# GAT edge loop: destination logits summed over their three bf16 parts in PSUM, read directly by the vector engine, with renumbered `s_z` counts

A Trainium2 kernel in raw Bass, reviewed for correctness before it was run.

## The reference

~~~python
import numpy as np
import jax
import jax.numpy as jnp
def _softmax(x, axis=-1):
    return jax.nn.softmax(x, axis=axis)
def _gelu(x):
    return jax.nn.gelu(x, approximate=True)
def _silu(x):
    return jax.nn.silu(x)
def _sigmoid(x):
    return jax.nn.sigmoid(x)
def _layernorm(x, axis=-1, eps=1e-05):
    m = jnp.mean(x, axis=axis, keepdims=True)
    v = jnp.var(x, axis=axis, keepdims=True)
    return (x - m) / jnp.sqrt(v + eps)
def _scatter_add(tgt, idx, src, axis=0):
    return tgt.at[idx].add(src)
def _segment_sum(src, seg, n):
    return jax.ops.segment_sum(src, seg, n)
kernel_name = 'mk_gnn_resnorm_d2_gnn_r8_7e2000'
def setup_inputs(seed: int=0):
    np.random.seed(seed)
    _w = jnp.asarray
    def _rec_inputs():
        import jax
        import jax.numpy as jnp
        _gk = jax.random.key(seed)
        x = -0.0003713 + 1 * jax.random.normal(jax.random.fold_in(_gk, 1), (12500, 256), jnp.float32)
        src = jax.random.randint(jax.random.fold_in(_gk, 2), (200000,), 0, 12500, jnp.int32)
        dst = jax.random.randint(jax.random.fold_in(_gk, 3), (200000,), 0, 12500, jnp.int32)
        _o = jnp.argsort(dst, stable=True)
        src = src[_o]
        dst = dst[_o]
        edge_attr_4 = 0.000126197 + 0.999763 * jax.random.normal(jax.random.fold_in(_gk, 11), (200000, 4), jnp.float32)
        edge_attr_8 = jax.random.uniform(jax.random.fold_in(_gk, 12), (200000, 8), jnp.float32, 0.0, 1)
        return (x, src, dst, edge_attr_4, edge_attr_8)
    x, src, dst, edge_attr_4, edge_attr_8 = _rec_inputs()
    def _L0_gnn_setup():
        import jax, jax.numpy as jnp
        import numpy as np
        N_NODES = 6250
        N_EDGES = 100000
        IN_DIM = 256
        HEADS = 4
        OUT_DIM = 64
        NEG_SLOPE = 0.2
        EPS = 1e-16
        key = jax.random.key(seed)
        ks = jax.random.split(key, 6)
        x = jax.random.normal(ks[0], (N_NODES, IN_DIM), dtype=jnp.float32)
        edge_index = jax.random.randint(ks[1], (2, N_EDGES), 0, N_NODES, dtype=jnp.int64)
        W = jax.random.normal(ks[2], (IN_DIM, HEADS * OUT_DIM), dtype=jnp.float32) * 0.05
        att_src = jax.random.normal(ks[3], (HEADS, OUT_DIM), dtype=jnp.float32) * 0.05
        att_dst = jax.random.normal(ks[4], (HEADS, OUT_DIM), dtype=jnp.float32) * 0.05
        bias = jnp.zeros((HEADS * OUT_DIM,), dtype=jnp.float32)
        skip_W = jax.random.normal(ks[5], (IN_DIM, HEADS * OUT_DIM), dtype=jnp.float32) * 0.05
        return {'x': x, 'edge_index': edge_index, 'W': W, 'att_src': att_src, 'att_dst': att_dst, 'bias': bias, 'skip_W': skip_W}
    _L0_gnn_all = _L0_gnn_setup()
    _L0_gnn_in = {k: v for k, v in _L0_gnn_all.items() if k in ('W', 'att_src', 'att_dst', 'bias', 'skip_W')}
    del _L0_gnn_all
    def _L1_gnn_setup():
        import jax, jax.numpy as jnp
        import numpy as np
        N_NODES = 2500
        N_EDGES = 40000
        MUL = 64
        NUM_BASIS = 8
        INV_SQRT3 = 0.5773502691896258
        EPS = 1e-05
        key = jax.random.key(seed)
        k = jax.random.split(key, 16)
        return {'node_hiddens': jax.random.normal(k[0], (N_NODES, 4 * MUL), dtype=jnp.float32), 'edge_attr': jax.random.uniform(k[1], (N_EDGES, NUM_BASIS), dtype=jnp.float32), 'edge_sh': jax.random.normal(k[2], (N_EDGES, 4), dtype=jnp.float32), 'w1_s': jax.random.normal(k[3], (MUL, MUL), dtype=jnp.float32), 'w1_v': jax.random.normal(k[4], (MUL, MUL), dtype=jnp.float32), 'wsc_s': jax.random.normal(k[5], (MUL, MUL), dtype=jnp.float32), 'wsc_v': jax.random.normal(k[6], (MUL, MUL), dtype=jnp.float32), 'w2_s': jax.random.normal(k[7], (2 * MUL, MUL), dtype=jnp.float32), 'w2_v': jax.random.normal(k[8], (2 * MUL, MUL), dtype=jnp.float32), 'fc_w1': jax.random.normal(k[9], (NUM_BASIS, 64), dtype=jnp.float32), 'fc_w2': jax.random.normal(k[10], (64, 64), dtype=jnp.float32), 'fc_w3': jax.random.normal(k[11], (64, 4 * MUL), dtype=jnp.float32), 'g_s': jnp.ones((MUL,), dtype=jnp.float32), 'g_v': jnp.ones((MUL,), dtype=jnp.float32), 'edge_index': jax.random.randint(k[12], (2, N_EDGES), 0, N_NODES)}
    _L1_gnn_all = _L1_gnn_setup()
    _L1_gnn_in = {k: v for k, v in _L1_gnn_all.items() if k in ('w1_s', 'w1_v', 'wsc_s', 'wsc_v', 'w2_s', 'w2_v', 'fc_w1', 'fc_w2', 'fc_w3', 'g_s', 'g_v')}
    del _L1_gnn_all
    return {'x': x, 'src': src, 'dst': dst, 'edge_attr_4': edge_attr_4, 'edge_attr_8': edge_attr_8, 'L0_gnn_W': _L0_gnn_in['W'], 'L0_gnn_att_src': _L0_gnn_in['att_src'], 'L0_gnn_att_dst': _L0_gnn_in['att_dst'], 'L0_gnn_bias': _L0_gnn_in['bias'], 'L0_gnn_skip_W': _L0_gnn_in['skip_W'], 'L1_gnn_w1_s': _L1_gnn_in['w1_s'], 'L1_gnn_w1_v': _L1_gnn_in['w1_v'], 'L1_gnn_wsc_s': _L1_gnn_in['wsc_s'], 'L1_gnn_wsc_v': _L1_gnn_in['wsc_v'], 'L1_gnn_w2_s': _L1_gnn_in['w2_s'], 'L1_gnn_w2_v': _L1_gnn_in['w2_v'], 'L1_gnn_fc_w1': _L1_gnn_in['fc_w1'], 'L1_gnn_fc_w2': _L1_gnn_in['fc_w2'], 'L1_gnn_fc_w3': _L1_gnn_in['fc_w3'], 'L1_gnn_g_s': _L1_gnn_in['g_s'], 'L1_gnn_g_v': _L1_gnn_in['g_v']}
def reference(x, src, dst, edge_attr_4, edge_attr_8, L0_gnn_W, L0_gnn_att_src, L0_gnn_att_dst, L0_gnn_bias, L0_gnn_skip_W, L1_gnn_w1_s, L1_gnn_w1_v, L1_gnn_wsc_s, L1_gnn_wsc_v, L1_gnn_w2_s, L1_gnn_w2_v, L1_gnn_fc_w1, L1_gnn_fc_w2, L1_gnn_fc_w3, L1_gnn_g_s, L1_gnn_g_v):
    import jax
    import jax.numpy as jnp
    def _L0_gnn_ref(x, edge_index, W, att_src, att_dst, bias, skip_W):
        import jax, jax.numpy as jnp
        import numpy as np
        N_NODES = 6250
        N_EDGES = 100000
        IN_DIM = 256
        HEADS = 4
        OUT_DIM = 64
        NEG_SLOPE = 0.2
        EPS = 1e-16
        N = x.shape[0]
        H, C = att_src.shape
        loops = jnp.arange(N, dtype=edge_index.dtype)
        src = jnp.concatenate([edge_index[0], loops])
        dst = jnp.concatenate([edge_index[1], loops])
        h = (x @ W).reshape(N, H, C)
        a_src = jnp.einsum('nhc,hc->nh', h, att_src)
        a_dst = jnp.einsum('nhc,hc->nh', h, att_dst)
        e = a_src[src] + a_dst[dst]
        e = jnp.where(e > 0, e, NEG_SLOPE * e)
        e_max = jax.ops.segment_max(e, dst, num_segments=N)
        alpha = jnp.exp(e - e_max[dst])
        denom = jax.ops.segment_sum(alpha, dst, num_segments=N)
        alpha = alpha / (denom[dst] + EPS)
        msg = h[src] * alpha[:, :, None]
        agg = jax.ops.segment_sum(msg, dst, num_segments=N)
        out = agg.reshape(N, H * C) + bias
        out = out + x @ skip_W
        out = jax.nn.elu(out)
        return out
    def _L1_gnn_ref(node_hiddens, edge_attr, edge_sh, w1_s, w1_v, wsc_s, wsc_v, w2_s, w2_v, fc_w1, fc_w2, fc_w3, g_s, g_v, edge_index):
        import jax, jax.numpy as jnp
        import numpy as np
        N_NODES = 2500
        N_EDGES = 40000
        MUL = 64
        NUM_BASIS = 8
        INV_SQRT3 = 0.5773502691896258
        EPS = 1e-05
        N = node_hiddens.shape[0]
        xs = node_hiddens[:, :MUL]
        xv = node_hiddens[:, MUL:].reshape(N, MUL, 3)
        h = jax.nn.silu(edge_attr @ fc_w1 * (1.0 / np.sqrt(float(NUM_BASIS))))
        h = jax.nn.silu(h @ fc_w2 * (1.0 / np.sqrt(64.0)))
        w = h @ fc_w3 * (1.0 / np.sqrt(64.0))
        wA, wB, wC, wD = jnp.split(w, 4, axis=1)
        inv = 1.0 / np.sqrt(float(MUL))
        sc_s = xs @ wsc_s * inv
        sc_v = jnp.einsum('nud,uv->nvd', xv, wsc_v) * inv
        ys = xs @ w1_s * inv
        yv = jnp.einsum('nud,uv->nvd', xv, w1_v) * inv
        src = edge_index[0]
        dst = edge_index[1]
        es = ys[dst]
        ev = yv[dst]
        sh0 = edge_sh[:, :1]
        sh1 = edge_sh[:, 1:]
        m0a = wA * es * sh0
        m0b = wD * jnp.einsum('eud,ed->eu', ev, sh1) * INV_SQRT3
        m1a = wB[:, :, None] * es[:, :, None] * sh1[:, None, :]
        m1b = wC[:, :, None] * ev * sh0[:, :, None]
        mid_s = jnp.concatenate([m0a, m0b], axis=1)
        mid_v = jnp.concatenate([m1a, m1b], axis=1)
        ns = jax.ops.segment_sum(mid_s, src, num_segments=N)
        nv = jax.ops.segment_sum(mid_v, src, num_segments=N)
        deg = jax.ops.segment_sum(jnp.ones((src.shape[0],), node_hiddens.dtype), src, num_segments=N)
        dn = jax.lax.rsqrt(jnp.maximum(deg, 1.0))
        ns = ns * dn[:, None]
        nv = nv * dn[:, None, None]
        inv2 = 1.0 / np.sqrt(2.0 * MUL)
        os_ = ns @ w2_s * inv2 + sc_s
        ov = jnp.einsum('nud,uv->nvd', nv, w2_v) * inv2 + sc_v
        os_ = os_ * jax.lax.rsqrt(jnp.mean(os_ * os_, axis=1, keepdims=True) + EPS) * g_s
        rms_v = jax.lax.rsqrt(jnp.mean(ov * ov, axis=(1, 2))[:, None, None] + EPS)
        ov = ov * rms_v * g_v[None, :, None]
        return jnp.concatenate([os_, ov.reshape(N, 3 * MUL)], axis=1)
    edge_index = jnp.stack([src, dst])
    x = _layernorm(x + _L0_gnn_ref(x, edge_index, L0_gnn_W, L0_gnn_att_src, L0_gnn_att_dst, L0_gnn_bias, L0_gnn_skip_W), axis=-1)
    x = _layernorm(x + _L1_gnn_ref(x, edge_attr_8, edge_attr_4, L1_gnn_w1_s, L1_gnn_w1_v, L1_gnn_wsc_s, L1_gnn_wsc_v, L1_gnn_w2_s, L1_gnn_w2_v, L1_gnn_fc_w1, L1_gnn_fc_w2, L1_gnn_fc_w3, L1_gnn_g_s, L1_gnn_g_v, edge_index), axis=-1)
    return x
_drawn_inputs = setup_inputs
def setup_inputs(seed=0):
    import zlib
    import numpy as np
    out = dict(_drawn_inputs(seed))
    spreads = {'L0_gnn_bias': (0.0, 0.1), 'L1_gnn_g_s': (1.0, 0.2), 'L1_gnn_g_v': (1.0, 0.2)}
    factors = {}
    for name, (base, spread) in spreads.items():
        noise = np.random.default_rng([zlib.crc32(name.encode()), seed]).standard_normal(out[name].shape)
        drawn = base * np.exp(spread * noise) if base else spread * noise
        out[name] = jnp.asarray(drawn.astype(out[name].dtype))
    for name, factor in factors.items():
        out[name] = (out[name] * factor).astype(out[name].dtype)
    return out
~~~

## The kernel before

This version passed the check below.

Parts that the change does not touch are left out, as marked.

~~~python
from contextlib import ExitStack
import numpy as np
import concourse.bass as bass
from concourse import mybir
F32 = mybir.dt.float32
BF16 = mybir.dt.bfloat16
I32 = mybir.dt.int32
ALU = mybir.AluOpType
ACT = mybir.ActivationFunctionType
AX = mybir.AxisListType
RMAX = bass.bass_isa.ReduceOp.max
ds = bass.ds
P = 128
NO_NODE = 1 << 20
GROUP = 4
PAIR = 2
CHUNK = 7
TURN = 4
def sizes(n_nodes, n_edges):
    nb = -(-n_nodes // (P * 2 * CHUNK)) * 2 * CHUNK
    ew = -(-n_edges // P)
    t = -(-(ew + nb - 1) // P) * P
# ... lines 23 to 41 left out
def kernel_body(nc, x, xT, edges_sd, window_ends, ea8, ea4, W, WT, att_src, att_dst, bias, skip_W,
                                w1_s, w1_v, wsc_s, wsc_v, w2_s, w2_v, fc_w1, fc_w2, fc_w3, g_s, g_v, out,
                                n_nodes, n_edges):
    NB, NP, EW, T = sizes(n_nodes, n_edges)
    D = x.shape[1]
    H, C = att_src.shape
    MUL = w1_s.shape[0]
    NBAS = fc_w1.shape[0]
    HW = D + H
    WR = D + 4
    OR = D + 1
    NG, NU, NC = T // GROUP, T // PAIR, T // P
    NQ = -(-NC // 4)
    SLOPE, EPS = 0.2, 1e-5
# ... lines 56 to 58 left out
    def dram(name, shape, dt):
        return nc.dram_tensor(name, shape, dt).ap()
# ... lines 61 to 66 left out
    ZERO = -(-(NP + P) // (NG * 32))
    part = [dram(f"part{k}", [NG * 32 * ZERO, OR], F32) for k in range(GROUP)]
    with ExitStack() as ctx:
        def sb(name, shape, dt=F32):
            return ctx.enter_context(nc.sbuf_tensor(name, shape, dt))
        def sem(name):
            return ctx.enter_context(nc.semaphore(name))
        def sems(prefix, names):
            return [sem(f"{prefix}_{n}") for n in names.split()]
        PS = ctx.enter_context(nc.psum_tensor("PS", [P, 8, 512], F32))
# ... lines 77 to 99 left out
        lt = sb("lt", [P, NB, 2 * H])
        ac3 = sb("ac3", [P, NB, 3, 2 * H], BF16)
        pself = sb("pself", [P, NB, H])
        rden = sb("rden", [P, NB, H])
# ... lines 104 to 113 left out
        BIG = max(NB * HW, 2 * EW + 2 * T + 4 * NC * P)
        big = sb("big", [P, BIG])
        acc = big[:, 0:NB * HW].rearrange("p (b d) -> p b d", d=HW)
        ARENA = 11400
        arena = sb("arena", [P, ARENA])
# ... lines 119 to 121 left out
            used[0] = at + n
            assert used[0] <= ARENA
            return arena[:, at:at + n]
        TABLES = 2 * EW + 2 * T + 4 * NC * P
        ends = big[0:NB, 0:2 * EW].rearrange("p (s w) -> p s w", s=2)
        iota_t = big[:, 2 * EW:2 * EW + T]
        stepm = big[0:NB, 2 * EW + T:2 * EW + 2 * T]
        at = 2 * EW + 2 * T
        sd_in = big[:, at:at + 2 * NC * P].bitcast(I32).rearrange("p (c w e) -> p c w e", c=NC, w=2)
        sd_f = big[:, at + 2 * NC * P:at + 4 * NC * P].rearrange("p (c w e) -> p c w e", c=NC, w=2)
        sd_parts = big[:, at:at + NC * P].bitcast(BF16).rearrange("p (c w e) -> p c w e", c=NC, w=2)
        x_in = cut(4 * CHUNK * P, True).rearrange("p (s k n) -> p s k n", s=2, k=2)
        sd_dst = big[:, at + NC * P:at + 2 * NC * P].rearrange("p (c e) -> p c e", c=NC)
        sd_row = cut(4 * CHUNK * P + NC * P, True)[:, 4 * CHUNK * P:].rearrange("p (c e) -> p c e", c=NC)
        h_out = cut(2 * CHUNK * HW).rearrange("p (s k d) -> p s k d", s=2, k=CHUNK)
        bounds = sb("bounds", [P, 2])
        cnt = sb("cnt", [P, 8])
        two = sb("two", [P, 33])
        b128 = sb("b128", [P, NC])
        tile_col = sb("tile_col", [P, NC])
        wcol = sb("wcol", [P, NC], I32)
        hg = cut(TURN * GROUP * HW, True).rearrange("p (s k d) -> p s k d", s=TURN, k=GROUP)
        oh = cut(TURN * GROUP * P).rearrange("p (s k n) -> p s k n", s=TURN, k=GROUP)
        ots = cut(GROUP * P).bitcast(BF16).rearrange("p (s k e) -> p s k e", s=2, k=GROUP)
        wst = cut(2 * GROUP * WR).rearrange("p (s k d) -> p s k d", s=2, k=GROUP)
        eat, t1, t2, h1, h2 = (cut(2 * 2 * P).rearrange("p (s e) -> p s e", s=2) for _ in range(5))
        otp = PS[:, 0, 0:GROUP * P // 2].bitcast(BF16).rearrange("p (k e) -> p k e", k=GROUP)
        sidx = sb("sidx", [P, TURN, GROUP], I32)
        za = sb("za", [P, 2, GROUP, H])
        ad = sb("ad", [P, 2, GROUP, 2 * H])
        zb = sb("zb", [P, 2, GROUP, H])
        sh = sb("sh", [P, TURN, GROUP, 4])
        b_h = cut(TURN * D, True).rearrange("p (s d) -> p s d", s=TURN)
        b_x = cut(TURN * D).rearrange("p (s d) -> p s d", s=TURN)
        b_xT = cut(TURN * 2 * P).rearrange("p (s k n) -> p s k n", s=TURN, k=2)
        b_v = cut(TURN * D).rearrange("p (s d) -> p s d", s=TURN)
        b_e = cut(TURN * D).rearrange("p (s d) -> p s d", s=TURN)
        b_x1 = cut(TURN * 2 * D).rearrange("p (s d) -> p s d", s=TURN)
        b_x1T = cut(2 * 2 * P).rearrange("p (s k n) -> p s k n", s=2, k=2)
        stat = sb("stat", [P, TURN, 6])
        mv = sb("mv", [P, TURN, 4])
        wt = cut(TURN * PAIR * WR, True).rearrange("p (s k d) -> p s k d", s=TURN, k=PAIR)
        c_ot = cut(2 * PAIR * P // 2).bitcast(BF16).rearrange("p (s k e) -> p s k e", s=2, k=PAIR)
        c_otf = cut(2 * PAIR * P).rearrange("p (s k e) -> p s k e", s=2, k=PAIR)
        mid = cut(2 * PAIR * 2 * D).rearrange("p (s k c u) -> p s k c u", s=2, k=PAIR, c=8)
        midT = cut(2 * PAIR * 4 * P).rearrange("p (s k c e) -> p s k c e", s=2, k=PAIR, c=4)
        oT_sb = cut(4 * P).rearrange("p (j e) -> p j e", j=4)
        o_sb = cut(2 * PAIR * OR).rearrange("p (s k d) -> p s k d", s=2, k=PAIR)
        same = cut(TURN * PAIR * P).rearrange("p (s k e) -> p s k e", s=TURN, k=PAIR)
        o_cmb = cut(GROUP * OR).rearrange("p (k d) -> p k d", k=GROUP)
        evs = cut(PAIR * 3 * MUL).rearrange("p (k d u) -> p k d u", k=PAIR, d=3)
        evt = cut(PAIR * MUL).rearrange("p (k u) -> p k u", k=PAIR)
        c_row = sb("c_row", [P, 2, PAIR], I32)
        c_src = sb("c_src", [P, TURN, PAIR])
        c_parts = sb("c_parts", [2, TURN, PAIR * P], BF16)
        c_cnt = sb("c_cnt", [P, TURN, PAIR])
        c_d = sb("c_d", [P, TURN, PAIR])
        c_idx = sb("c_idx", [P, TURN, PAIR], I32)
        d_p = cut(TURN * GROUP * OR, True).rearrange("p (s k d) -> p s k d", s=TURN, k=GROUP)
        d_x = cut(TURN * 2 * D).rearrange("p (s d) -> p s d", s=TURN)
        d_o = cut(TURN * D).rearrange("p (s d) -> p s d", s=TURN)
# ... lines 183 to 187 left out
        m_buf = d_out[:, :, :].rearrange("p s d -> p (s d)")
        m_row = m_buf[:, 0:HW]
        m_val = m_buf[:, HW:HW + H * P].rearrange("p (h e) -> p h e", h=H)
        m_out = m_buf[:, HW + H * P:HW + (H + 1) * P]
        m_idx = sb("m_idx", [P, 1], I32)
        m_dst = sb("m_dst", [P, 1])
# ... lines 194 to 200 left out
        s_hps, s_hev, s_sdin, s_sdf, s_sdst, s_sdp, s_sdT, s_amax, s_gmax, s_lg, s_self, s_acc0, s_dl = sems(
            "s", "hps hev sdin sdf sdst sdp sdT amax gmax lg self acc0 dl")
        (s_idx, s_oh, s_otp, s_ots, s_ad, s_z, s_p, s_msg, s_agg, s_acc, s_f1, s_t1, s_h1, s_f2, s_t2, s_h2, s_f3,
         s_wev) = sems("a", "idx oh otp ots ad z p msg agg acc f1 t1 h1 f2 t2 h2 f3 wev")
        slots = "0 1 2 3"
        s_hg, s_otst, s_ea, s_sh, s_wst = (sems(f"a_{n}", slots) for n in ("hg", "otst", "ea", "sh", "wst"))
        (s_rden, s_bt, s_bsum, s_bskip, s_bv, s_bm, s_be, s_belu, s_bs, s_bmv, s_brstd, s_bx1, s_bxp, s_bxT, s_by,
         s_bout) = sems("b", "rden t sum skip v m e elu s mv rstd x1 xp xT y out")
# ... lines 209 to 217 left out
        TAB_WINDOWS, TAB_STEPS = 5, 8
        T_BANK = (3, 1)
        SD_PARTS = 7
        LG_PARTS, LG_SELF = 10, 13
        HUGE, RANGE = 1e30, 60.0
        N_W_ATT = 2 + 2 * H
        N_W = 2 + 8 + 2 + 2 * 6 + 4 + 1
        NCH = NB // CHUNK
# ... lines 226 to 236 left out
        def _(sp):
# ... lines 238 to 250 left out
            def load_x(c, s, before):
                wait(sp, s_hps, before)
                sp.dma_start(x_in[:, s, :, :], xv[:, :, ds(c * (CHUNK * P), CHUNK * P)]).then_inc(s_xin[s], 16)
            for c in range(2):
                load_x(c, c, 0)
# ... lines 256 to 282 left out
            def step_a(g, s, there):
# ... lines 284 to 286 left out
                if there(g):
# ... lines 288 to 290 left out
                    wait(sp, s_wev, 6 * (g - 3))
                    sp.dma_start(sh[:, s, :, :], ea4[:, ds(g * GROUP, GROUP), :]).then_inc(s_sh[s], 16)
                n = (s + 1) % TURN
                if there(g + 1):
# ... lines 295 to 309 left out
            def step_b(b, s, there):
                n = (s + 3) % TURN
                if there(b + 3):
# ... lines 313 to 317 left out
                    sp.dma_start(b_x[:, n, :], one(xb, b + 3)).then_inc(s_bin[n], 16)
                    sp.dma_start(b_xT[:, n, :, :], xv[:, :, ds((b + 3) * P, P)]).then_inc(s_bin[n], 16)
                m = (s - 3) % TURN
                if there(b - 3):
# ... lines 322 to 330 left out
            def step_c(u, s, there):
                if there(u + 4):
# ... lines 333 to 337 left out
                    sp.dma_start(c_parts[:, s, :].rearrange("w (k e) -> w k e", k=PAIR),
                                 src_tab[ds((u + 4) * PAIR, PAIR), :, :].rearrange("k w e -> w k e")).then_inc(s_cin[s], 16)
                n = (s + 3) % TURN
                if there(u + 3):
# ... lines 342 to 362 left out
        def _(pool):
# ... lines 364 to 431 left out
            def step_c(u, s, there):
# ... lines 433 to 440 left out
                if there(u):
                    wait_apart(pool, s_cix, 3 * (u + 1))
                    for k in range(PAIR):
# ... lines 444 to 446 left out
                        pool.indirect_dma_start(part[q], bass.IndirectOffsetOnAxis(ap=c_idx[:, s, k:k + 1], axis=0),
                                                o_cmb[:, q, :], None, compute_op=ALU.add).then_inc(s_add[q], 16)
            steps(pool, NU, 6, 0, step_c)
            ob = out.rearrange("(b p) d -> b p d", p=P)
# ... lines 451 to 466 left out
        def _(act):
# ... lines 468 to 470 left out
            def evacuate_h(c, s, stored):
                wait_apart(act, s_hst[s], stored)
                for k in range(CHUNK):
                    wait_apart(act, s_hps, CHUNK * c + k + 1)
                    a.copy(h_out[:, s, k, :], PS[:, k, 0:HW]).then_inc(s_hev, 1)
                    a.copy(logits[:, ds(c * CHUNK + k, 1), 0:2 * H].rearrange("p o j -> p (o j)"),
                           PS[:, k, D:D + 2 * H]).then_inc(s_hev, 1)
            for c in range(2):
# ... lines 479 to 485 left out
                a.copy(srcF[:, q * 4 * P:q * 4 * P + n], PS[:, q % 2, 0:n]).then_inc(s_sdT, 1)
            with when_wide(act):
                act.wait_ge(s_sdT, NQ)
                with act.Fori(0, T) as t:
                    wait_apart(act, s_mdone, t + 1)
                    a.copy(m_idx[:, :], srcF[:, ds(t, 1)])
                    a.copy(m_dst[:, :], dloc[:, ds(t, 1)]).then_inc(s_mcol, 1)
            act.wait_ge(s_lg, LG_SELF)
            a.activation(pself[:, :, :], lt[:, :, 0:H], ACT.Exp).then_inc(s_self, 1)
            act.wait_ge(s_sdT, NQ)
            def sources(g, s):
                a.copy(sidx[:, s, :], srcF[:, ds(g * GROUP, GROUP)]).then_inc(s_idx, 1)
            def step_a(g, s, there):
                n, m, o = (s + 1) % TURN, (s - 1) % TURN, (s - 3) % TURN
                def radial_weights(i):
                    wait(act, s_f3, 2 * (g - 3) + i + 1)
                    for k in (2 * i, 2 * i + 1):
                        a.mul(wst[:, o % 2, k, 0:2 * MUL], PS[:, 4 + i, k % 2 * D:k % 2 * D + 2 * MUL],
                              sh[:, o, k, 0:1]).then_inc(s_wev, 1)
                    a.copy(wst[:, o % 2, 2 * i:2 * i + 2, 2 * MUL:D],
                           PS[:, 4 + i, :].rearrange("p (k d) -> p k d", k=2)[:, :, 2 * MUL:D]).then_inc(s_wev, 1)
                if there(g - 3):
                    wait(act, s_wst[m], landed(g - 5, m) if there(g - 5) else 0)
                    wait(act, s_sh[o], landed(g - 3, o))
                    a.copy(wst[:, o % 2, :, D:WR], sh[:, o, :, :])
                    radial_weights(0)
                if there(g - 1):
                    wait(act, s_z, 5 * g)
                    a.activation(hg[:, m, :, D:HW], za[:, m % 2, :, :], ACT.Exp).then_inc(s_p, 1)
                if there(g - 3):
                    radial_weights(1)
                if there(g + 3):
                    sources(g + 3, (s + 3) % TURN)
                if there(g - 1):
                    wait(act, s_f2, g)
                    wait(act, s_h2, g - 2)
                    a.activation(t2[:, m % 2, :], PS[:, 7, 0:2 * P], ACT.Tanh, scale=0.5).then_inc(s_t2, 1)
                if there(g + 1):
                    wait(act, s_f1, g + 2)
                    wait(act, s_h1, g)
                    a.activation(t1[:, n % 2, :], PS[:, 6, 0:2 * P], ACT.Tanh, scale=0.5).then_inc(s_t1, 1)
                if there(g + 1):
                    wait(act, s_otp, g + 2)
                    wait(act, s_otst[m], landed(g - 1, m) if there(g - 1) else 0)
                    wait(act, s_ad, g)
                    a.copy(ots[:, n % 2, :, :], otp).then_inc(s_ots, 1)
            steps(act, NG, 3, 3, step_a)
            def step_b(b, s, there):
                m, o, n = (s - 1) % TURN, (s - 2) % TURN, (s + 1) % TURN
                if there(b + 1):
                    wait(act, s_bv, b + 2)
                    wait(act, s_bs, b - 2)
                    a.activation(b_e[:, n, :], b_v[:, n, :], ACT.Relu, scale=-1.0).then_inc(s_bm, 1)
                if there(b + 1):
                    wait(act, s_bm, b + 2)
                    a.activation(b_e[:, n, :], b_e[:, n, :], ACT.Exp, scale=-1.0).then_inc(s_be, 1)
                if there(b - 2):
                    maps = PS[:, 3 + s % 2, :].rearrange("p (j m u) -> p j m u", j=2, m=2)
                    wait(act, s_by, b - 1)
                    a.copy(acc[:, ds(b - 2, 1), 0:D].rearrange("p o (j u) -> p (o j) u", j=2), maps[:, :, 0, :]
                           ).then_inc(s_bout, 1)
                    a.copy(b_x1[:, o, D:].rearrange("p (j u) -> p j u", j=2), maps[:, :, 1, :]).then_inc(s_bout, 1)
# ... lines 548 to 552 left out
            def step_c(u, s, there):
# ... lines 554 to 564 left out
                if there(u + 1):
                    wait_apart(act, s_cix, 3 * (u - 2))
                    a.copy(c_src[:, n, :], srcF[:, ds((u + 1) * PAIR, PAIR)]).then_inc(s_csl, 1)
                if there(u - 2):
                    wait(act, s_coT, u - 1)
# ... lines 570 to 577 left out
                if s % 2 and there(u + 4):
                    wait_apart(act, s_cyg[s // 2], landed(u, s, PAIR) if there(u) else 0)
                    a.copy(c_row[:, s // 2, :], y_row[:, ds(u + 3, PAIR)]).then_inc(s_crow, 2)
                if there(u - 1):
                    transposed(1)
# ... lines 583 to 600 left out
        def _(pe):
            mm = nc.tensor.matmul
            pe.wait_ge(s_const, 1)
            pe.wait_ge(s_tab, TAB_WINDOWS)
            mm(PS[0:NB, 7, 64:65], upper[0:NB, 0:NB], cnt[0:NB, 3:4], start=True, stop=True).then_inc(s_tabp, 1)
            pe.wait_ge(s_tab, TAB_STEPS)
            for c in range(NC):
# ... lines 608 to 658 left out
            def step_a(g, s, there):
                n, m, p, o = (s + 1) % TURN, (s - 1) % TURN, (s - 2) % TURN, (s - 3) % TURN
                def third_layer(i):
                    wait(pe, s_h2, g - 2)
                    wait(pe, s_wev, 6 * (g - 4) + 3 * i + 3)
                    for k in range(2):
                        last = mm(PS[:, 4 + i, k * D:(k + 1) * D], h2[i * MUL:(i + 1) * MUL, o % 2, k * P:(k + 1) * P],
                                  fc3[i * MUL:(i + 1) * MUL, :], start=True, stop=True)
                    last.then_inc(s_f3, 1)
                def sums(k):
                    t = GROUP * (g - 2) + k
                    wait(pe, s_msg, t + 1)
                    wait(pe, s_acc, t - 1)
                    mm(PS[:, 2 + k % 2, 0:HW], oh[:, p, k, :], hg[:, p, k, :], start=True, stop=True).then_inc(s_agg, 1)
                if there(g - 3):
                    third_layer(0)
                if there(g - 2):
                    sums(0)
                    sums(1)
                if there(g - 3):
                    third_layer(1)
                if there(g):
                    b = numbers(pe, block_row, g * GROUP, GROUP, NB)
                if there(g - 2):
                    sums(2)
                    sums(3)
                if there(g - 1):
                    wait(pe, s_h1, g)
                    wait(pe, s_h2, g - 1)
                    mm(PS[:, 7, 0:2 * P], fc2[:, :], h1[:, m % 2, :], start=True, stop=True).then_inc(s_f2, 1)
                if there(g + 1):
                    wait(pe, s_ea[n], landed(g + 1, n))
                    wait(pe, s_h1, g + 1)
                    mm(PS[:, 6, 0:2 * P], fc1[:, :], eat[0:2 * NBAS, n % 2, :], start=True, stop=True).then_inc(s_f1, 1)
                if there(g):
                    wait(pe, s_ots, g + 1)
                    wait(pe, s_z, 5 * (g - 1) + 1)
                    for k in range(GROUP):
                        last = mm(PS[:, 1, k * 6 * H:(k + 1) * 6 * H], ots[:, s % 2, k, :],
                                  ac3[:, ds(b[k], 1), :, :].rearrange("p o i j -> p (o i j)"), start=True, stop=True)
                    last.then_inc(s_ad, 1)
                if there(g + 1):
                    wait(pe, s_oh, g + 2)
                    wait(pe, s_ots, g + 1)
                    for k in range(GROUP):
                        last = nc.tensor.transpose(otp[:, k, :], oh[:, n, k, :].bitcast(BF16)[:, 1::2], ident_b[:, :])
                    last.then_inc(s_otp, 1)
            steps(pe, NG, 1, 3, step_a)
            pe.wait_ge(s_acc, GROUP * NG)
            pe.wait_ge(s_wev, 6 * NG)
            def step_b(b, s, there):
                m, n = (s - 1) % TURN, (s + 2) % TURN
                if there(b - 2):
                    wait(pe, s_bxT, b - 1)
                    wait(pe, s_bout, 2 * (b - 3))
                    for j in range(2):
                        last = mm(PS[:, 3 + n % 2, j * D:(j + 1) * D], b_x1T[:, n % 2, j, :],
                                  wm[:, j, :, :].rearrange("p m u -> p (m u)"), start=True, stop=True)
                    last.then_inc(s_by, 1)
                if there(b + 2):
                    wait(pe, s_bin[n], landed(b + 2, n, 3))
                    wait(pe, s_bv, b + 1)
                    mm(PS[:, n % 2, 0:D], b_xT[:, n, 0, :], skw[:, 0, :], start=True, stop=False)
                    mm(PS[:, n % 2, 0:D], b_xT[:, n, 1, :], skw[:, 1, :], start=False, stop=False)
                    mm(PS[:, n % 2, 0:D], ones[0:1, :], brow[:, :], start=False, stop=True).then_inc(s_bskip, 1)
                if there(b - 1):
                    wait(pe, s_bx1, 2 * b)
# ... lines 726 to 731 left out
            def step_c(u, s, there):
# ... lines 733 to 741 left out
                if there(u - 2):
                    wait(pe, s_cmT, PAIR * (u - 1))
                    wait(pe, s_coTsb, u - 2)
                    for first, n_comps in ((0, 1), (1, 3)):
                        for k in range(PAIR):
                            last = mm(PS[k * MUL:(k + 1) * MUL, 4, first * P:(first + n_comps) * P], w2m[:, min(first, 1), :],
                                      midT[:, s % 2, k, first:first + n_comps, :].rearrange("p c e -> p (c e)"),
                                      start=True, stop=True, tile_position=(0, k * MUL))
                    last.then_inc(s_coT, 1)
                if n % 2 == 0 and there(u + 1):
# ... lines 752 to 754 left out
                if n % 2 == 0 and there(u + 1):
                    wait(pe, s_cotf, u + 3)
                    wait(pe, s_cmid, u)
                    for k in range(PAIR):
                        last = mm(PS[:, 0, k * D:(k + 1) * D], c_otf[:, n // 2, k, :],
                                  acc[:, ds(b[k], 1), 0:D].rearrange("p o d -> p (o d)"), start=True, stop=True)
                    last.then_inc(s_cy, 2)
# ... lines 762 to 776 left out
                if there(u + 1):
                    wait(pe, s_cin[n], landed(u + 1, n, 2 - n % 2))
                    wait(pe, s_csame, PAIR * (u + 1))
                    mm(PS[:, 2, 0:PAIR * P], ones_b[:, :], c_parts[:, n, :], start=True, stop=True).then_inc(s_csr, 1)
            steps(pe, NU, 1, 3, step_c)
            pe.wait_ge(s_ccmb, NU)
# ... lines 783 to 792 left out
        def _(dve):
# ... lines 794 to 842 left out
            v.tensor_tensor(sd_f[:, :, 1, :], sd_in[:, :, 1, :],
                            b128[:, :].rearrange("p (c o) -> p c o", o=1).to_broadcast([P, NC, P]),
                            ALU.subtract).then_inc(s_sdf, 1)
            dve.wait_ge(s_sdf, 1)
            v.tensor_copy(sd_parts[:, :, 0, :], sd_f[:, :, 0, :]).then_inc(s_sdf, 1)
            dve.wait_ge(s_sdf, 2)
            v.tensor_tensor(sd_parts[:, :, 1, :], sd_f[:, :, 0, :], sd_parts[:, :, 0, :], ALU.subtract).then_inc(s_sdf, 1)
            dl = sd_f[:, :, 1, :]
            v.tensor_scalar(sd_row, dl, 0.0, None, ALU.is_ge).then_inc(s_sdf, 1)
# ... lines 852 to 855 left out
            dve.wait_ge(s_sdf, 6)
            v.scalar_tensor_tensor(sd_row, sd_dst, -float(NP), sd_row, ALU.add, ALU.mult).then_inc(s_sdf, 1)
            dve.wait_ge(s_sdf, SD_PARTS)
            v.memset(big[:, 2 * EW + 2 * T + NC * P:TABLES - 2 * NC * P], 0.0).then_inc(s_acc0, 1)
# ... lines 860 to 870 left out
            link_lg(v.tensor_scalar(lt[:, :, 0:H], a_src, -1.0, None, ALU.mult))
            v.tensor_reduce(amax[:, H:], lt[:, :, 0:H].rearrange("p b h -> p h b"), AX.X, ALU.max).then_inc(s_amax, 1)
            dve.wait_ge(s_gmax, 1)
            link_lg(v.tensor_copy(top, gmax[:, 0:H].rearrange("p (o h) -> p o h", o=1).to_broadcast([P, NB, H])))
# ... lines 875 to 877 left out
            for q in range(NQ):
# ... lines 879 to 883 left out
                v.tensor_scalar(y_row[:, q * 2 * P:q * 2 * P + n // 2].rearrange("p (v k) -> p v k", k=PAIR), odd,
                                float(NP), None, ALU.add).then_inc(s_dl, 1)
            with when_wide(dve):
                dve.wait_ge(s_dl, NQ)
                v.tensor_copy(top, a_src).then_inc(s_mdone, 1)
                with dve.Fori(0, T) as t:
                    b = dve.value_load(block_row[:, ds(t, 1)], min_val=0, max_val=NB - 1)
                    dve.wait_ge(s_mps, t + 1)
                    v.tensor_scalar(m_out, PS[:, 1, 0:P], part_no[:, 0:1], -HUGE, ALU.not_equal, ALU.mult).then_inc(s_mc, 1)
                    dve.wait_ge(s_mc, t * 3 + 1)
                    v.tensor_tensor(m_val, PS[:, 0, :].rearrange("p (h e) -> p h e", h=H),
                                    m_out.rearrange("p (o e) -> p o e", o=1).to_broadcast([P, H, P]), ALU.add
                                    ).then_inc(s_mc, 1)
                    dve.wait_ge(s_mc, t * 3 + 2)
                    v.tensor_reduce(m_red[:, :], m_val, AX.X, ALU.max).then_inc(s_mc, 1)
                    dve.wait_ge(s_mc, t * 3 + 3)
                    dve.wait_ge(s_mdone, t + 1)
                    x = logits[:, ds(b, 1), 2 * H:].rearrange("p o h -> p (o h)")
                    v.tensor_tensor(x, x, m_red[:, :], ALU.max).then_inc(s_mdone, 1)
                dve.wait_ge(s_mdone, T + 1)
            link_lg(v.tensor_tensor(lt[:, :, H:], logits[:, :, H:2 * H], top, ALU.add))
            link_lg(leaky(top, lt[:, :, H:]))
            link_lg(v.tensor_copy(ac3[:, :, 0, :], logits[:, :, H:]))
            link_lg(v.tensor_tensor(lt[:, :, :], logits[:, :, H:], ac3[:, :, 0, :], ALU.subtract))
            link_lg(v.tensor_copy(ac3[:, :, 1, :], lt[:, :, :]))
            link_lg(v.tensor_tensor(ac3[:, :, 2, :], lt[:, :, :], ac3[:, :, 1, :], ALU.subtract))
            assert lg[0] == LG_PARTS
            link_lg(v.tensor_tensor(lt[:, :, 0:H], a_src, logits[:, :, H:2 * H], ALU.add))
            link_lg(leaky(lt[:, :, 0:H], lt[:, :, 0:H]))
            link_lg(v.tensor_tensor(lt[:, :, 0:H], lt[:, :, 0:H], top, ALU.subtract))
            assert lg[0] == LG_SELF
            dve.wait_ge(s_dl, NQ)
            v.tensor_scalar(valid[:, :], dloc[:, :], 0.0, None, ALU.is_ge).then_inc(s_dl, 1)
            dve.wait_ge(s_dl, NQ + 1)
            v.scalar_tensor_tensor(valid[:, :], dloc[:, :], float(P), valid[:, :], ALU.is_lt, ALU.mult).then_inc(s_dl, 1)
            for s in range(2):
                dve.wait_ge(s_hst[s], 16 * (NCH // 2))
            dve.wait_ge(s_acc0, 5 if BIG > TABLES else 4)
            def step_a(g, s, there):
                n, m, o = (s + 2) % TURN, (s - 1) % TURN, (s - 2) % TURN
                def half_silu(to, t, z):
                    return v.scalar_tensor_tensor(to, t, 1.0, z, ALU.add, ALU.mult)
                def message(k):
                    x = hg[:, o, k, 0:D].rearrange("p (h c) -> p h c", h=H)
                    v.tensor_tensor(x, x, hg[:, o, k, D:HW].rearrange("p (h o) -> p h o", o=1).to_broadcast([P, H, C]),
                                    ALU.mult).then_inc(s_msg, 1)
                def add_up(k):
                    t = GROUP * (g - 2) + k
                    wait(dve, s_agg, t + 1)
                    wait(dve, s_acc, t)
                    x = acc[:, ds(b[k], 1), :].rearrange("p o d -> p (o d)")
                    v.tensor_tensor(x, x, PS[:, 2 + k % 2, 0:HW], ALU.add).then_inc(s_acc, 1)
                if there(g - 2):
                    wait(dve, s_p, g - 1)
                    message(0)
                    message(1)
                    message(2)
                    b = numbers(dve, block_row, (g - 2) * GROUP, GROUP, NB)
                if there(g - 1):
                    wait(dve, s_ad, g)
                    v.tensor_reduce(ad[:, m % 2, :, :],
                                    PS[:, 1, 0:GROUP * 6 * H].rearrange("p (k i j) -> p k j i", k=GROUP, i=3),
                                    AX.X, ALU.add).then_inc(s_z, 1)
                if there(g):
                    wait(dve, s_t1, g + 1)
                    wait(dve, s_f2, g - 1)
                    half_silu(h1[:, s % 2, :], t1[:, s % 2, :], PS[:, 6, 0:2 * P]).then_inc(s_h1, 1)
                if there(g - 1):
                    wait(dve, s_hg[m], landed(g - 1, m, GROUP))
                    wait(dve, s_z, 5 * g - 4)
                    v.tensor_tensor(za[:, m % 2, :, :], hg[:, m, :, D:HW], ad[:, m % 2, :, 0:H], ALU.add).then_inc(s_z, 1)
                if there(g - 2):
                    add_up(0)
                if there(g - 1):
                    wait(dve, s_z, 5 * g - 3)
                    leaky(zb[:, m % 2, :, :], za[:, m % 2, :, :]).then_inc(s_z, 1)
                if there(g - 2):
                    message(3)
                if there(g - 1):
                    wait(dve, s_z, 5 * g - 2)
                    v.tensor_tensor(za[:, m % 2, :, :], zb[:, m % 2, :, :], ad[:, m % 2, :, H:], ALU.subtract
                                    ).then_inc(s_z, 1)
                if there(g - 2):
                    add_up(1)
                    wait(dve, s_t2, g - 1)
                    wait(dve, s_f3, 2 * (g - 3))
                    half_silu(h2[:, o % 2, :], t2[:, o % 2, :], PS[:, 7, 0:2 * P]).then_inc(s_h2, 1)
                    add_up(2)
                if there(g - 1):
                    wait(dve, s_z, 5 * g - 1)
                    v.tensor_scalar(za[:, m % 2, :, :], za[:, m % 2, :, :], 0.0, None, ALU.min).then_inc(s_z, 1)
                if there(g - 2):
                    add_up(3)
                if there(g + 2):
                    wait(dve, s_agg, GROUP * (g - 1))
                    v.tensor_tensor(oh[:, n, :, :],
                                    iota_n[:, :].rearrange("p (o n) -> p o n", o=1).to_broadcast([P, GROUP, P]),
                                    dloc[:, ds((g + 2) * GROUP, GROUP)].rearrange("p (k o) -> p k o", o=1
                                                                                  ).to_broadcast([P, GROUP, P]),
                                    ALU.is_equal).then_inc(s_oh, 1)
            steps(dve, NG, 2, 2, step_a)
            dve.wait_ge(s_acc, T)
            dve.wait_ge(s_self, 1)
            v.tensor_tensor(rden[:, :, :], acc[:, :, D:HW], pself[:, :, :], ALU.add).then_inc(s_rden, 1)
            dve.wait_ge(s_rden, 1)
            v.reciprocal(rden[:, :, :], rden[:, :, :]).then_inc(s_rden, 1)
            dve.wait_ge(s_rden, 2)
            def mean_and_variance(s, b, done):
                wait_apart(dve, done, 3 * b + 1)
                v.bn_aggr(mv[:, s, 0:2], stat[:, s, :]).then_inc(done, 1)
            def variance_plus_eps(s, b, done):
                wait(dve, done, 3 * b + 2)
                v.tensor_scalar(mv[:, s, 2:3], mv[:, s, 1:2], EPS, None, ALU.add).then_inc(done, 1)
            def normalized(to, of, s):
                return v.tensor_scalar(to, of, mv[:, s, 0:1], mv[:, s, 3:4], ALU.subtract, ALU.mult)
            def step_b(b, s, there):
                n, m = (s + 1) % TURN, (s - 1) % TURN
                if there(b + 1):
                    hs4 = b_h[:, n, :].rearrange("p (h c) -> p h c", h=H)
                    wait_apart(dve, s_bt, 2 * (b + 2))
                    v.tensor_tensor(hs4, hs4, rden[:, ds(b + 1, 1), :].rearrange("p o (h c) -> p (o h) c", c=1
                                                                                 ).to_broadcast([P, H, C]),
                                    ALU.mult).then_inc(s_bsum, 1)
                if there(b):
                    wait(dve, s_be, b + 1)
                    v.scalar_tensor_tensor(b_e[:, s, :], b_e[:, s, :], -1.0, b_x[:, s, :], ALU.add, ALU.add
                                           ).then_inc(s_belu, 1)
                if there(b + 1):
                    wait(dve, s_bsum, b + 2)
                    wait(dve, s_bskip, b + 2)
                    v.tensor_tensor(b_v[:, n, :], b_h[:, n, :], PS[:, n % 2, 0:D], ALU.add).then_inc(s_bv, 1)
                if there(b):
                    wait(dve, s_belu, b + 1)
                    v.scalar_tensor_tensor(b_v[:, s, :], b_v[:, s, :], 0.0, b_e[:, s, :], ALU.max, ALU.add
                                           ).then_inc(s_bs, 1)
                if there(b - 1):
# ... lines 1020 to 1032 left out
            def step_c(u, s, there):
# ... lines 1034 to 1061 left out
                if there(u):
                    wait(dve, s_cpr, 5 * u + 1)
                    v.tensor_tensor(evt[:, :, :], evs[:, :, 0, :], evs[:, :, 1, :], ALU.add).then_inc(s_cpr, 1)
                    wait(dve, s_cpr, 5 * u + 2)
                    v.tensor_tensor(mid[:, s % 2, :, 2:8:2, :], spread(q), sh1, ALU.mult).then_inc(s_cpr, 1)
                    v.tensor_tensor(mid[:, s % 2, :, 3:8:2, :], y[:, :, 1:4, :], spread(w[:, :, 0, 1, :]), ALU.mult)
                    wait(dve, s_cpr, 5 * u + 3)
                    v.tensor_tensor(evt[:, :, :], evt[:, :, :], evs[:, :, 2, :], ALU.add).then_inc(s_cpr, 1)
                if there(u - 2):
                    wait(dve, s_cix, 3 * u - 5)
# ... lines 1072 to 1077 left out
                if there(u - 2):
                    wait(dve, s_cix, 3 * u - 4)
                    for k in range(PAIR):
                        wait(dve, s_add[m % 2 * PAIR + k], 8 * (u - 6) + 16 - 8 * (m % 2) if there(u - 6) else 0)
                    v.tensor_tensor(c_idx[:, m, :], c_d[:, m, :], c_src[:, m, :], ALU.add).then_inc(s_cix, 1)
            steps(dve, NU, 0, 2, step_c)
            def step_d(b, s, there):
# ... lines 1085 to 1091 left out
                if there(b + 1):
                    wait(dve, s_ddn, b + 2)
                    wait(dve, s_dx[n], landed(b + 1, n))
                    v.scalar_tensor_tensor(d_o[:, n, :], PS[:, n, 0:D], d_n[:, n, 1:2], d_x[:, n, D:], ALU.mult,
                                           ALU.add).then_inc(s_do, 1)
                if there(b):
                    wait(dve, s_dsq, b + 1)
                    v.tensor_scalar(d_n[:, s, 2:4], d_n[:, s, 6:8], EPS, None, ALU.add).then_inc(s_dms, 1)
                if there(b - 1):
                    wait(dve, s_dn, 2 * b)
                    v.tensor_tensor(d_z[:, m, :], d_z[:, m, :], d_x[:, m, 0:D], ALU.add).then_inc(s_dz, 1)
                if there(b + 2):
                    wait(dve, s_dsum, b + 3)
# ... lines 1105 to 1121 left out
_WEIGHTS = ["bias", "skip_W", "w1_s", "w1_v", "wsc_s", "wsc_v", "w2_s", "w2_v", "fc_w1", "fc_w2", "fc_w3", "g_s", "g_v"]
def kernel(**inputs):
# ... lines 1124 to 1154 left out
    aps = {k: nc.dram_tensor(f"in_{k}", v.shape, mybir.dt.from_np(v.dtype), kind="ExternalInput").ap()
           for k, v in arrays.items()}
    out = nc.dram_tensor("out", [np_, x.shape[1]], F32, kind="ExternalOutput").ap()
# ... lines 1158 to 1161 left out
~~~

## The change

Each edge tile looks up its destination logits with a one-hot matmul against `ac3`, which holds three bf16 parts of every fp32 value. The three parts used to land side by side in PSUM bank 1, and a `tensor_reduce` summed them into the SBUF tile `ad`. Now three matmuls per tile accumulate them in place in `a_dst`, smallest part first, and the add and the subtract of the attention chain read `a_dst` directly. This drops one vector instruction per group and the `ad` buffer, so the `s_z` chain goes from five increments per group to four.

~~~diff
--- before.py
+++ after.py
@@ -145,11 +145,11 @@
         ots = cut(GROUP * P).bitcast(BF16).rearrange("p (s k e) -> p s k e", s=2, k=GROUP)
         wst = cut(2 * GROUP * WR).rearrange("p (s k d) -> p s k d", s=2, k=GROUP)
         eat, t1, t2, h1, h2 = (cut(2 * 2 * P).rearrange("p (s e) -> p s e", s=2) for _ in range(5))
         otp = PS[:, 0, 0:GROUP * P // 2].bitcast(BF16).rearrange("p (k e) -> p k e", k=GROUP)
+        a_dst = PS[:, 1, 0:GROUP * 2 * H].rearrange("p (k j) -> p k j", k=GROUP)
         sidx = sb("sidx", [P, TURN, GROUP], I32)
         za = sb("za", [P, 2, GROUP, H])
-        ad = sb("ad", [P, 2, GROUP, 2 * H])
         zb = sb("zb", [P, 2, GROUP, H])
         sh = sb("sh", [P, TURN, GROUP, 4])
         b_h = cut(TURN * D, True).rearrange("p (s d) -> p s d", s=TURN)
         b_x = cut(TURN * D).rearrange("p (s d) -> p s d", s=TURN)
@@ -509,9 +509,9 @@
                     wait(act, s_sh[o], landed(g - 3, o))
                     a.copy(wst[:, o % 2, :, D:WR], sh[:, o, :, :])
                     radial_weights(0)
                 if there(g - 1):
-                    wait(act, s_z, 5 * g)
+                    wait(act, s_z, 4 * g)
                     a.activation(hg[:, m, :, D:HW], za[:, m % 2, :, :], ACT.Exp).then_inc(s_p, 1)
                 if there(g - 3):
                     radial_weights(1)
                 if there(g + 3):
@@ -691,12 +691,14 @@
                     wait(pe, s_h1, g + 1)
                     mm(PS[:, 6, 0:2 * P], fc1[:, :], eat[0:2 * NBAS, n % 2, :], start=True, stop=True).then_inc(s_f1, 1)
                 if there(g):
                     wait(pe, s_ots, g + 1)
-                    wait(pe, s_z, 5 * (g - 1) + 1)
+                    wait(pe, s_z, 4 * (g - 1) - 1)
                     for k in range(GROUP):
-                        last = mm(PS[:, 1, k * 6 * H:(k + 1) * 6 * H], ots[:, s % 2, k, :],
-                                  ac3[:, ds(b[k], 1), :, :].rearrange("p o i j -> p (o i j)"), start=True, stop=True)
+                        for i in (2, 1, 0):
+                            last = mm(a_dst[:, k, :], ots[:, s % 2, k, :],
+                                      ac3[:, ds(b[k], 1), i, :].rearrange("p o j -> p (o j)"), start=(i == 2),
+                                      stop=(i == 0))
                     last.then_inc(s_ad, 1)
                 if there(g + 1):
                     wait(pe, s_oh, g + 2)
                     wait(pe, s_ots, g + 1)
@@ -938,40 +940,35 @@
                     message(0)
                     message(1)
                     message(2)
                     b = numbers(dve, block_row, (g - 2) * GROUP, GROUP, NB)
-                if there(g - 1):
-                    wait(dve, s_ad, g)
-                    v.tensor_reduce(ad[:, m % 2, :, :],
-                                    PS[:, 1, 0:GROUP * 6 * H].rearrange("p (k i j) -> p k j i", k=GROUP, i=3),
-                                    AX.X, ALU.add).then_inc(s_z, 1)
                 if there(g):
                     wait(dve, s_t1, g + 1)
                     wait(dve, s_f2, g - 1)
                     half_silu(h1[:, s % 2, :], t1[:, s % 2, :], PS[:, 6, 0:2 * P]).then_inc(s_h1, 1)
                 if there(g - 1):
                     wait(dve, s_hg[m], landed(g - 1, m, GROUP))
-                    wait(dve, s_z, 5 * g - 4)
-                    v.tensor_tensor(za[:, m % 2, :, :], hg[:, m, :, D:HW], ad[:, m % 2, :, 0:H], ALU.add).then_inc(s_z, 1)
+                    wait(dve, s_ad, g)
+                    v.tensor_tensor(za[:, m % 2, :, :], hg[:, m, :, D:HW], a_dst[:, :, 0:H], ALU.add).then_inc(s_z, 1)
                 if there(g - 2):
                     add_up(0)
                 if there(g - 1):
-                    wait(dve, s_z, 5 * g - 3)
+                    wait(dve, s_z, 4 * g - 3)
                     leaky(zb[:, m % 2, :, :], za[:, m % 2, :, :]).then_inc(s_z, 1)
                 if there(g - 2):
                     message(3)
                 if there(g - 1):
-                    wait(dve, s_z, 5 * g - 2)
-                    v.tensor_tensor(za[:, m % 2, :, :], zb[:, m % 2, :, :], ad[:, m % 2, :, H:], ALU.subtract
+                    wait(dve, s_z, 4 * g - 2)
+                    v.tensor_tensor(za[:, m % 2, :, :], zb[:, m % 2, :, :], a_dst[:, :, H:], ALU.subtract
                                     ).then_inc(s_z, 1)
                 if there(g - 2):
                     add_up(1)
                     wait(dve, s_t2, g - 1)
                     wait(dve, s_f3, 2 * (g - 3))
                     half_silu(h2[:, o % 2, :], t2[:, o % 2, :], PS[:, 7, 0:2 * P]).then_inc(s_h2, 1)
                     add_up(2)
                 if there(g - 1):
-                    wait(dve, s_z, 5 * g - 1)
+                    wait(dve, s_z, 4 * g - 1)
                     v.tensor_scalar(za[:, m % 2, :, :], za[:, m % 2, :, :], 0.0, None, ALU.min).then_inc(s_z, 1)
                 if there(g - 2):
                     add_up(3)
                 if there(g + 2):
~~~

## The check

The check is the build for the chip, then a run in the instruction-level simulator with its race detector on. The run must end, and the outputs must be finite and agree with the reference within bounds. The ways it can end:

A. it passes
B. a data race: two accesses to the same memory (SBUF, PSUM or DRAM) that nothing orders, a PSUM bank conflict among them
C. a semaphore race: a wait that different increments can meet, or an increment or clear that is not ordered with a wait and can change what the wait sees
D. deadlock or hang: instructions wait on each other for ever, whether the build finds the cycle, the simulator stops, or the run times out
E. NaN or inf turns up in an output or on the way
F. wrong values: finite, but they differ from the reference by more than the check allows
G. a read of memory that was never written or still holds another tile's data, or an access out of bounds
H. the build refuses the kernel: no space, an operand or instruction that the hardware rules do not allow, or a check of the builder such as low-precision accumulation
I. the chip stops the program with an error

## The review, before the run

**Bank 1, `a_dst`: PE writes, DVE reads (least trust).** There is one copy of `a_dst`. The old reader was a single reduce at the start of the chain. It now has two readers per group: the `za` add on `a_dst[:, :, 0:H]` and, two links later, the subtract on `a_dst[:, :, H:]`. PE may write group g only after the subtract of group g-1.

Group j leaves `s_z` at 4j+1 (add), 4j+2 (leaky), 4j+3 (subtract) and 4j+4 (min). The count needed for j = g-1 is therefore 4g-1. The code has `wait(pe, s_z, 4 * (g - 1) - 1)`, which is 4g-5, the subtract of group g-2. The old `5 * (g - 1) + 1` did name group g-1. The new wait is one group short.

**Does something else order it when g >= 2?** Yes. In the same PE trip, `sums(3)` waits for `s_acc` at t-1 = 4(g-2)+2. That is `add_up(1)` of group g-2, which DVE issues in trip g after the subtract of group g-1. `wait(pe, s_h2, g - 1)` also needs the `h2` instruction that follows that subtract. The steady state is covered by DVE order.

**At g = 1?** `there(g - 2)` is false, so `sums` does not run.
- `wait(pe, s_h2, g - 1)` asks for 0.
- `wait(pe, s_h1, g + 1)` asks for 2, which is `h1` of group 1. DVE issues it in trip 1 before the `za` add of group 0.
- `s_ots` >= 2 comes from ACT trip 0, where `there(g - 1)` is false, so no `s_z` wait precedes it; its `s_ad` wait is for 0.
- The `s_z` wait itself asks for -1.

PE can therefore start overwriting bank 1 with group 1 while DVE has yet to read group 0's `a_dst`, in both the add and the subtract. The add also waits for the gather through `s_hg`, which PE does not. No shown edge orders the two engines. The omitted SP lines feed PE only through `s_ea`. At this trip nothing there should depend on group 0's attention chain.

This is a write-after-read race on the same bytes and a possible bank collision. If PE wins, group 0 uses group 1's logits.

**Other `s_z` waits.** The DVE waits 4g-3, 4g-2 and 4g-1 match the add, leaky and subtract of group g-1. ACT's `4 * g` matches the min. All increments come from DVE in order, so no wait is ambiguous.

**`s_ad`.** It still rises once per group, on the last of twelve matmuls. The add waits for g, and the subtract follows it. ACT's `wait(act, s_ad, g)` still protects `ots`.

**Accumulation flags.** The groups for k = 0..3 run one after another, each with start on i = 2 and stop on i = 0. The Trainium skill's PSUM page says a starting matmul clears the written bits of the bank's written quadrants, not the data. Finished slices survive, and no other matmul enters bank 1 between a group's parts.

**Operands.** `ac3[:, ds(b[k], 1), i, :]` flattens to 2H = 8 columns, matching `a_dst[:, k, :]`. Each DVE instruction takes one PSUM input and writes SBUF, which is legal. No use of `ad` remains in the shown code.

**Numerics.** The parts go into fp32 smallest first, equivalent to the old reduce up to rounding. Rows with an empty one-hot give zero as before.

**Leaving the loop.** `pe.wait_ge(s_acc, GROUP * NG)` follows the last subtract in DVE order, so step_b's reuse of bank 1 is safe.

**Deadlock.** The PE wait is weaker than before, and no new cycle appears.

Chances: A 9, B 83, C 1, D 2, E 1, F 3, G 0, H 1, I 0.

Forecast: B.

## The result

The version failed with a data race.

~~~text
PsumBankConflict: PSUM bank conflict (core 0): PE WRITE(PS) and the earlier DVE READ(PS) both use PSUM bank 1, partitions 0-31, and nothing orders them: the earlier instruction is DVE instruction #77 and engine PE is only synchronized with DVE instructions through #74. Two engines may not access one 2048-byte PSUM bank within the same 32-partition quadrant at the same time, reads included and whether or not their bytes overlap (here partitions 0-127 on DVE and 0-127 on PE): the bank is one single-ported RAM per partition and the hardware does not arbitrate. On trn2 the NEFF runs to completion and NRT reports TRAINIUM_NC_ERROR_TYPE_PSUM_COLLISION (NRT_EXEC_COMPLETED_WITH_ERR, code 1004), a colliding read can return corrupted data and a colliding Activation or DVE write is mostly dropped; measured for every pairing of a PE write, an Activation read or write and a DVE read or write in one block, clean across quadrants and across banks. Order the two with a semaphore wait, or put them on different banks. (neuron-cc's scheduler fences such pairs, in a pass concourse does not run; Tile serializes the accesses to each PSUM bank.)
Prior Instruction I-8697 : DVE TensorTensor wait:S[a_z]>=2 out=[dt.float32@za_set:[[32, 128], [1, 16]]] in=[dt.float32@zb_set:[[32, 128], [1, 16]], dt.float32@PS_set+516:[[4096, 128], [8, 4], [1, 4]]] op=AluOpType.subtract  update:S[a_z]++1
Current Instruction I-4829 :  PE Matmult out=[dt.float32@PS_set+512:[[4096, 128], [1, 8]]] in=[dt.bfloat16@ac3_set:R[PE_tmp_4827][[2352, 128], [1, 8]], dt.bfloat16@arena_set+12928:[[22800, 128], [1, 128]]] start_tensor_calc=True stop_tensor_calc=False tile_size=(128, 128) tile_position=(0, 0) 
~~~

## The repair

A later version passed the same check. Against the failing version:

~~~diff
--- before.py
+++ after.py
@@ -686,19 +686,19 @@
                     wait(pe, s_h1, g)
                     wait(pe, s_h2, g - 1)
                     mm(PS[:, 7, 0:2 * P], fc2[:, :], h1[:, m % 2, :], start=True, stop=True).then_inc(s_f2, 1)
                 if there(g + 1):
                     wait(pe, s_ea[n], landed(g + 1, n))
                     wait(pe, s_h1, g + 1)
                     mm(PS[:, 6, 0:2 * P], fc1[:, :], eat[0:2 * NBAS, n % 2, :], start=True, stop=True).then_inc(s_f1, 1)
                 if there(g):
                     wait(pe, s_ots, g + 1)
-                    wait(pe, s_z, 4 * (g - 1) - 1)
+                    wait(pe, s_z, 4 * (g - 1) + 3)
                     for k in range(GROUP):
                         for i in (2, 1, 0):
                             last = mm(a_dst[:, k, :], ots[:, s % 2, k, :],
                                       ac3[:, ds(b[k], 1), i, :].rearrange("p o j -> p (o j)"), start=(i == 2),
                                       stop=(i == 0))
                     last.then_inc(s_ad, 1)
                 if there(g + 1):
                     wait(pe, s_oh, g + 2)
                     wait(pe, s_ots, g + 1)
~~~

## Why

**The fault.** Bank 1 holds one copy of `a_dst`, and every group reuses it. PE writes it with twelve matmuls. DVE now reads it twice per group: the add into `za` takes `a_dst[:, :, 0:H]`, and two links later the subtract takes `a_dst[:, :, H:]`.

The `s_z` chain has four increments per group. Group j passes 4j+1 at the add, 4j+2 at leaky, 4j+3 at the subtract and 4j+4 at the min. Before it writes group g, PE must see group g-1's subtract, which is 4(g-1)+3. The line asks for less:

`wait(pe, s_z, 4 * (g - 1) - 1)`

That equals 4(g-2)+3, the right link of the wrong group. The old `5 * (g - 1) + 1` named group g-1's `tensor_reduce`, then the bank's only reader in this loop.

**Why trip 1.** For g >= 2 other waits cover the gap. In the same PE trip, `sums(3)` needs `s_acc` at 4(g-2)+2, which is `add_up(1)` of group g-2. `wait(pe, s_h2, g - 1)` needs group g-2's `h2`. DVE issues both in its trip g, after the subtract of group g-1.

At g = 1 neither helps. `there(g - 2)` is false, so `sums` does not run. The `s_h2` wait asks for 0 and the `s_z` wait for -1. The last DVE event PE knows is `wait(pe, s_h1, g + 1)`, the `h1` of group 1, which DVE issues in trip 1 before group 0's add, leaky and subtract.

**Fit with the message.**
- The DVE instruction is a subtract with `wait:S[a_z]>=2`. That is 4g-2 at g = 1, so it belongs to group 0.
- It reads `PS_set+516`, which is bank 1 (512) plus H = 4.
- The PE instruction writes eight columns at `PS_set+512` with start set and stop clear: k = 0, i = 2.
- Its stationary operand sits at `arena_set+12928`. With `hg` of 4160 and `oh` of 2048 floats first in the arena, `ots` starts at bf16 element 12416, and slot 1 is 512 further on. So the group is odd, as group 1 is.
- If each op counts as one instruction, `h1`, add, leaky and subtract are four in a row. That matches "through #74" against "#77".

The matmul's columns 516 to 519 are among those the subtract reads, so this is a write-after-read race on the same bytes as well as a bank conflict. The add is equally unordered; the tool named only the subtract.

**The repair.** Its single changed line asks for `4 * (g - 1) + 3`, group g-1's subtract. At g = 1 that is 3. DVE issues the add before the subtract and the subtract itself waits for leaky, so one wait covers both reads. This restores the missing edge and is a cure. The accumulating matmuls, their start and stop flags, the direct PSUM reads and the other renumbered waits stay as they were, and the version passes, so they were not at fault. No new cycle arises: group 0's subtract needs `s_ad` from PE's previous trip, which precedes this wait in PE order.

**Not settled.** The definitions of `wait` and `steps` are left out, so the handling of a negative target is inferred; the earlier version also used one. That only trip 1 was exposed is reasoned from the code. The one report shown does not tell whether any value would have come out wrong.

## On a chip

It can fail there too: the PSUM page reports that a TensorE write and a VectorE read on one bank and quadrant at the same time raise `PSUM_COLLISION` (status 1004), with mostly wrong data for the reader. By the code, PE could also overwrite group 0's logits before DVE reads them, since the add waits for a gather that PE does not wait for; how often either would happen was not run.

## The review in hindsight

The forecast and the cause were right. The deciding step was to write out the new numbering, add at 4j+1 and subtract at 4j+3, and set the PE target against it: "The code has `wait(pe, s_z, 4 * (g - 1) - 1)`, which is 4g-5, the subtract of group g-2."

The second step mattered as much. The review did not stop at the weak wait. It found that `s_acc` and `s_h2` hide it for g >= 2, and then took g = 1, where `there(g - 2)` drops `sums` and the `s_h2` and `s_z` targets fall to 0 and -1. It noted that the `s_h1` wait reaches only `h1` of group 1, which DVE issues before group 0's add, and the tool's #74 and #77 fit that.

The review named the overlap on the same bytes first and the bank collision second. The message reports the bank rule, and its addresses show the overlap too.

## What to carry to other kernels

When a change removes a staging buffer that held a copy of PSUM data, its consumers become readers of the PSUM bank, and the writer must wait until all of them have finished reading. Renumber each wait by naming the link and the group it must reach, then put the first few trips in as numbers. A wait that is one group short can be hidden in the steady state by other semaphores, so check the early trips where those waits are skipped or their targets are zero or below.
